# A change to a kernel

A Trainium2 kernel in raw Bass. Each change is traced through the code before it is run; then its result is given, and at the end why.

## The inputs

From the reference program:

~~~python
kernel_name = 'mk_metaformer_d1_conv_nchw512_r4_1ee51f'
~~~

The reference program's inputs, by name, type and shape:

~~~text
x: float32 [16, 128, 16, 16]
L0_conv_w_pw1: float32 [256, 128]
L0_conv_w_pw2: float32 [128, 256]
L0_conv_star_scale: float32 [1]
L0_conv_star_bias: float32 [1]
L0_conv_rw_fc1_w: float32 [64, 128, 1, 1]
L0_conv_rw_fc1_b: float32 [64]
L0_conv_rw_conv_w: float32 [64, 64, 1, 1]
L0_conv_rw_conv_b: float32 [64]
L0_conv_rw_fc2_w: float32 [1024, 64, 1, 1]
L0_conv_rw_fc2_b: float32 [1024]
L0_conv_sp_fc1_w: float32 [64, 128, 3, 3]
L0_conv_sp_fc1_b: float32 [64]
L0_conv_sp_fc2_w: float32 [1024, 64, 3, 3]
L0_conv_sp_fc2_b: float32 [1024]
L0_conv_complex_weights: float32 [16, 9, 4, 2]
L0_conv_spatial_weights: float32 [16, 16, 4]
L0_ffn_gate_w: float32 [8, 128]
L0_ffn_w1: float32 [8, 384, 128]
L0_ffn_w3: float32 [8, 384, 128]
L0_ffn_w2: float32 [8, 128, 384]
~~~

## The kernel

This version passes the check below. Parts that the changes do not touch are left out, as marked.

~~~python
from contextlib import ExitStack
import numpy as np
import concourse.bass as bass
from concourse import mybir
ALU = mybir.AluOpType
ACT = mybir.ActivationFunctionType
AX = mybir.AxisListType
F32 = mybir.dt.float32
F32R = mybir.dt.float32r
I32 = mybir.dt.int32
U32 = mybir.dt.uint32
ds = bass.ds
P = 128
DIM = 128
MED = 2 * DIM
NF = 4
SIZE = 16
FS = SIZE // 2 + 1
PIX = SIZE * SIZE
BATCH = 16
PAIRS = BATCH // 2
HALF = 64
TAPS = 9
PAD = SIZE + 2
NTOK = BATCH * PIX
TILES = NTOK // P
E = 8
HID = 384
HC = HID // P
SLOT_TILES = 2 * TILES + E
BUFS = 8
AHEAD = 5
LN_C_EPS = 1e-6
LN_T_EPS = 1e-5
def fourier_tables():
    h = np.arange(8)[:, None]
    w = np.arange(16)[None, :]
    forward = np.zeros((2, P, P), np.float64)
    inverse = np.zeros((2, P, P), np.float64)
    sel = np.zeros((2, 2, SIZE * FS, 2, P), np.float64)
    def at(ky, kx):
        return (ky % SIZE) * FS + kx
    for par in range(2):
        kys = range(par, SIZE, 2)
        full = [(ky, kx) for ky in kys for kx in range(1, 8)]
        full += [(ky, kx) for ky in kys if 0 < ky < 8 for kx in (0, 8)]
        real = [(ky, kx) for ky in kys if ky in (0, 8) for kx in (0, 8)]
        assert 2 * len(full) + len(real) == P
        for n, (ky, kx) in enumerate(full):
            th = (2 * np.pi / SIZE) * (ky * h + kx * w)
            re, im = n, n + 64
            forward[par, :, re] = np.cos(th).ravel()
            forward[par, :, im] = -np.sin(th).ravel()
            inverse[par, re] = 2 * np.cos(th).ravel() / PIX
            inverse[par, im] = -2 * np.sin(th).ravel() / PIX
            if kx in (0, 8):
                terms = [(at(ky, kx), 0.5, 0.5), (at(-ky, kx), 0.5, -0.5)]
            else:
                terms = [(at(ky, kx), 1.0, 1.0)]
            for b, cr, ci in terms:
                sel[0, 0, b, par, re] += cr
                sel[0, 0, b, par, im] += cr
                sel[1, 1, b, par, re] -= ci
                sel[1, 1, b, par, im] += ci
        for n, (ky, kx) in enumerate(real):
            row = (len(full) + n) if n < 2 else (64 + len(full) + n - 2)
            cs = np.cos((2 * np.pi / SIZE) * (ky * h + kx * w)).ravel()
            forward[par, :, row] = cs
            inverse[par, row] = cs / PIX
            sel[0, 0, at(ky, kx), par, row] = 1.0
    inverse = np.concatenate([inverse, inverse * np.array([1.0, -1.0])[:, None, None]], axis=2)
    sel = sel.transpose(2, 0, 1, 3, 4).reshape(SIZE * FS, 2, 4, P)
    return (forward.transpose(1, 0, 2).astype(np.float32), inverse.transpose(1, 0, 2).astype(np.float32),
            np.ascontiguousarray(sel.astype(np.float32)))
def wait_done(eng, sem, count):
    if isinstance(count, int) and count <= 0:
        return
    eng.wait_ge(sem, count)
def wait_apart(eng, sem, count):
    if not isinstance(count, int):
        count = eng.to_reg(count)
        eng.wait_ge(sem, 1)
    wait_done(eng, sem, count)
def pair_loop(eng, step):
    step(0, 0)
    step(1, 1)
    with eng.Fori(1, PAIRS // 2 - 1) as n:
        for u in range(2):
            step(n * 2 + u, u)
    step(PAIRS - 2, 0)
    step(PAIRS - 1, 1)
def filter_loop(eng, step):
    for i in range(3):
        step(i, i % 2)
    with eng.Fori(1, PAIRS // 2 - 1) as n:
        for k in range(2):
            step(n * 2 + 1 + k, 1 - k)
    step(PAIRS - 1, 1)
# ... lines 99 to 106 left out
def first(i):
    return isinstance(i, int) and i == 0
def last(i, n):
    return isinstance(i, int) and i == n - 1
def deferred(i):
    return isinstance(i, int) and i >= PAIRS - 2
def flat(ap):
    return ap.rearrange("p a n -> p (a n)")
def metaformer(nc, io):
    with ExitStack() as ctx:
        def sb(name, shape, dt=F32):
            return ctx.enter_context(nc.sbuf_tensor(name, shape, dt))
        tn_dram = nc.dram_tensor("tn_dram", (NTOK, DIM), F32).ap()
        y_dram = nc.dram_tensor("y_dram", (2 * NTOK + SLOT_TILES * P, DIM), F32).ap()
        ident = sb("ident", [P, P])
        fwd = sb("fwd", [P, 2, P])
        inv = sb("inv", [P, 2, PIX])
        sp1 = sb("sp1", [P, TAPS, HALF])
        rw1 = sb("rw1", [P, HALF])
        rwc = sb("rwc", [P, P])
        sp1_b = sb("sp1_b", [P, 1])
        rw1_b = sb("rw1_b", [P, 1])
        rwc_b = sb("rwc_b", [P, 1])
        route_b = sb("route_b", [P, 2 * NF * 2])
        wp1 = sb("wp1", [P, MED])
        wp2 = sb("wp2", [P, 2, DIM])
        star_s = sb("star_s", [P, 1])
        star_b = sb("star_b", [P, 1])
        gate = sb("gate", [P, P])
        cw_a = sb("cw_a", [P, NF, 2])
        cw_b = sb("cw_b", [SIZE * FS - P, NF, 2])
        coef = sb("coef", [P, 6, P], F32R)
        coef_hl = sb("coef_hl", [NF, 2, 4 * P + PIX], F32R)
        sw_rows = sb("sw_rows", [NF, PIX])
# ... lines 141 to 144 left out
        T = sb("T", [P, TILES, DIM])
# ... lines 146 to 156 left out
        s_all = sb("s_all", [P, PAIRS, SIZE, SIZE])
# ... lines 158 to 168 left out
        RS = sb("RS", [P, 2, 2, PAIRS, P], F32R)
# ... lines 170 to 172 left out
        spec = sb("spec", [P, 2, PAIRS, 512])
# ... lines 174 to 177 left out
        with nc.sbuf_tensor("star", [P, 2, PAIRS, 512], F32) as star, nc.sbuf_tensor("buf", [P, 8, 512], F32) as buf:
            pass
        w_lo = sb("w_lo", [P, 8192], F32R)
        w3_hi = sb("w3_hi", [P, E * HID], F32R)
        xgt_hl = sb("xgt_hl", [P, 2, 2, P], F32R)
        relu_x, sq_x = buf[:, 0:2, :], buf[:, 2:4, :]
        fold = [[buf[:, 4 + 2 * u + e, :] for e in range(2)] for u in range(2)]
        vt_c = [[buf[:, 2 * u + m, :] for m in range(2)] for u in range(2)]
        tnt = [buf[:, 4, :], buf[:, 5, :]]
        sp2 = shared[:, 0:5 * NF * MED].rearrange("p (t n) -> p t n", t=5)
        sel = s_all[:, 0:4].rearrange("p (a b) c d -> p a (b c d)", a=2)
        sel_b = s_all[0:SIZE * FS - P, 4:8].rearrange("p (a b) c d -> p a (b c d)", a=2)
        def area(tensor, first_col):
            at = [first_col]
            def take(n):
                a = tensor[:, at[0]:at[0] + n]
                at[0] += n
                assert at[0] <= tensor.shape[1]
                return a
            return take
        vb = area(shared[:, :], 0)
# ... lines 199 to 222 left out
        silu, hid, hidt = ([ff(HID), ff(HID)] for _ in range(3))
        w1_hl = (RS[:].rearrange("p c g b m -> p (c g b m)")[:, 0:E * HID], w_lo[:, 0:E * HID])
        w3_hl = (w3_hi[:, :], w_lo[:, E * HID:2 * E * HID])
        cc = area(star_area, 0)
        ya, yb = ([cc(512) for _ in range(4)] for _ in range(2))
        bank = [ctx.enter_context(nc.psum_tensor(f"bank{n}", [P, 512], F32)) for n in range(8)]
        ps_tr, ps_r, ps_pw, ps_x, ps_conv = bank[0], bank[1], bank[2:4], bank[4:6], bank[6:8]
        ps_w, ps_v, ps_y = bank[0:3], (bank[3:5], bank[5:7]), bank[7]
        ps_tot, ps_rank, ps_idx = bank[0], bank[1], bank[2]
        p_x, p_y, p_h1, p_h3, p_ht = bank[0], bank[1], bank[2:4], bank[4:6], bank[6:8]
        S = {n: ctx.enter_context(nc.semaphore(n)) for n in (
            "consts_in tab_in x_in0 x_in1 x_in2 x_in3 route_in w1_in w3_in w2_in w_hi w_lo pad_zero coef_zero mhalf_set coef_ps "
            "coef_hi coef_lo coef_in a_stats a_aggr a_eps a_rstd a_norm a_tr a_xc a_xp a_pw a_conv a_rw1 a_relu_s "
            "a_relu_r a_rw2 a_rsum a_rows a_relu a_sq a_star a_fold a_dft a_spec r_cols r_full r_taps r_mm "
            "r_log r_max r_sub r_exp r_sum r_rec r_norm r_tr r_hi r_lo r_rows b_w b_sw b_p b_cross b_u b_y "
            "b_vt b_vts b_w2 b_t b_stats b_aggr b_eps b_rstd b_norm b_tn0 b_tn1 b_tr b_tnt "
            "b_gate b_logit q_iota q_tri q_dve q_ready q_exp_done q_count q_ranks q_oh_ready q_oh_used q_idx_done "
            "q_tables g_idx s_idx f_tr f_xh f_xt f_h f_silu f_act f_ht f_hts f_y f_ys "
            "c_in0 c_in1 c_in2 c_in3 rs_zero k_zero w_zero r_cat c_sum c_done out_sent").split()}
        S.update({f"{n}{b}": ctx.enter_context(nc.semaphore(f"{n}{b}")) for n in ("g_x", "y_out") for b in range(BUFS)})
        def star_at(j, i):
            return flat(star[:, j, ds(i, 1), :])
        def spec_at(lo, hi, e, i):
            return flat(spec[lo:hi, e, ds(i, 1), :])
        def tokens(i):
            return T[:, ds(i * 4, 4), :]
        def routing_rows(eng, kind):
            eng.wait_ge(S["r_hi"], 1)
            eng.wait_ge(S["r_lo"], 1)
            eng.wait_ge(S["rs_zero"], 1)
            for r in range(4):
                row = 16 * (1 - kind) + 4 * r
                eng.dma_start(RS[row:row + 4].rearrange("f c g b m -> f (c g b) m").bitcast(F32),
                              r_hl[:, r % 2, kind, :].bitcast(F32)).then_inc(S["r_rows"], 16)
        block = ctx.enter_context(nc.Block())
        @block.sync
        def _(sp):
            x_tiles = io["x"].rearrange("(t p) c -> p t c", p=P)
            for c in range(4):
                sp.dma_start(T[:, 8 * c:8 * c + 8, :], x_tiles[:, 8 * c:8 * c + 8, :]).then_inc(S[f"x_in{c}"], 16)
                if c == 0:
                    for dst, name in ((ident, "ident"), (wp1, "wp1"), (sp1, "sp1"), (rw1, "rw1"), (fwd, "fwd")):
                        sp.dma_start(dst[:], io[name]).then_inc(S["consts_in"], 16)
                    for g in range(2):
                        for dst, name in ((sp1_b, "sp1_b"), (rw1_b, "rw1_b"), (rwc_b, "rwc_b")):
                            sp.dma_start(dst[HALF * g:HALF * g + HALF], io[name]).then_inc(S["consts_in"], 16)
                    sp.wait_ge(S["w_zero"], 3)
                    for g in range(2):
                        sp.dma_start(rwc[HALF * g:HALF * g + HALF, HALF * g:HALF * g + HALF], io["rwc"])\
                            .then_inc(S["consts_in"], 16)
                    for dst, name in ((star_s, "star_s"), (star_b, "star_b")):
                        sp.dma_start(dst[:, :], io[name].partition_broadcast(P)).then_inc(S["consts_in"], 16)
            for dst, name in ((inv, "inv"), (wp2, "wp2"), (route_b, "route_b"),
                              (sw_rows, "sw_rows"), (cw_a, "cw_a"), (cw_b, "cw_b")):
                sp.dma_start(dst[:], io[name]).then_inc(S["tab_in"], 16)
            sp.dma_start(gate[:, 0:E], io["gate"]).then_inc(S["tab_in"], 16)
            sp.dma_start(sel, io["sel_a"]).then_inc(S["tab_in"], 16)
            sp.dma_start(sel_b, io["sel_b"]).then_inc(S["tab_in"], 16)
            sp.dma_start(sp2[0:HALF, 0:5], io["sp2_even"]).then_inc(S["route_in"], 16)
            sp.dma_start(sp2[HALF:P, 0:4], io["sp2_odd"]).then_inc(S["route_in"], 16)
            for g in range(2):
                sp.dma_start(rw2[HALF * g:HALF * g + HALF], io["rw2"]).then_inc(S["route_in"], 16)
            sp.wait_ge(S["coef_zero"], 1)
            sp.wait_ge(S["coef_hi"], 2)
            sp.wait_ge(S["coef_lo"], 2)
            for r in range(4):
                sp.dma_start(coef[4 * r:4 * r + 4, 0:4, :].bitcast(F32), coef_hl[:, r // 2, 0:4 * P].rearrange(
                    "f (c k) -> f c k", c=4).bitcast(F32)).then_inc(S["coef_in"], 16)
                sp.dma_start(coef[16 + 4 * r:20 + 4 * r, 4:6, :].bitcast(F32), coef_hl[:, r // 2, 4 * P:4 * P + PIX].rearrange(
                    "f (c k) -> f c k", c=2).bitcast(F32)).then_inc(S["coef_in"], 16)
            routing_rows(sp, 0)
            def store_tn(i, u):
                sp.wait_ge(S["b_norm"], i + 1)
                sp.dma_start(tn_dram[ds(i * (4 * P), 4 * P), :].rearrange("(q p) d -> p q d", p=P),
                             xn[:, u, :, :]).then_inc(S[f"b_tn{u}"], 16)
            pair_loop(sp, store_tn)
            sp.wait_ge(S["b_u"], 2 * PAIRS)
            sp.dma_start(w1s, io["w1"]).then_inc(S["w1_in"], 16)
            sp.dma_start(w3s, io["w3"]).then_inc(S["w3_in"], 16)
            sp.wait_ge(S["b_cross"], 2 * PAIRS)
            sp.dma_start(w2s, io["w2"]).then_inc(S["w2_in"], 16)
            for b in range(BUFS):
                sp.wait_ge(S[f"y_out{b}"], 16 * (SLOT_TILES // BUFS))
            y_tok = y_dram[0:2 * NTOK, :].rearrange("(k t p) d -> k p t d", k=2, p=P)
            for i in range(PAIRS):
                u = i % 4
                wait_done(sp, S["c_done"], i - 3)
                sp.dma_start(ya[u].rearrange("p (t d) -> p t d", t=4), y_tok[0, :, 4 * i:4 * i + 4, :])\
                    .then_inc(S[f"c_in{u}"], 16)
                sp.dma_start(yb[u].rearrange("p (t d) -> p t d", t=4), y_tok[1, :, 4 * i:4 * i + 4, :])\
                    .then_inc(S[f"c_in{u}"], 16)
        @block.gpsimd
        def _(pool):
            pool.memset(rwc[:, :], 0.0).then_inc(S["w_zero"], 1)
            pool.memset(gate[:, :], 0.0).then_inc(S["w_zero"], 1)
            pool.memset(sp2[:, 4], 0.0).then_inc(S["w_zero"], 1)
            pool.memset(mhalf[:, :], -0.5).then_inc(S["mhalf_set"], 1)
            pool.memset(xp[:].rearrange("p u g a b -> p (u g a b)"), 0.0).then_inc(S["pad_zero"], 1)
            pool.memset(coef[:].rearrange("p c k -> p (c k)").bitcast(F32), 0.0).then_inc(S["coef_zero"], 1)
            pool.memset(ones[:, :], 1.0).then_inc(S["q_tri"], 1)
            pool.memset(tri[:, :], 1.0).then_inc(S["q_tri"], 1)
# ... lines 324 to 328 left out
            pool.memset(rw_k[:, :], 0.0).then_inc(S["k_zero"], 1)
            pool.wait_ge(S["mhalf_set"], 1)
            def inv_std(aggr, added, done, eps, i, u):
                wait_apart(pool, S[aggr], i + 1)
                pool.tensor_scalar(var_eps[:, u, :], mv[:, u, :, 1], eps, None, ALU.add).then_inc(S[added], 1)
                wait_apart(pool, S[added], i + 1)
                pool.tensor_tensor(rstd[:, u, :], var_eps[:, u, :], mhalf[:, :], ALU.pow).then_inc(S[done], 1)
            def border(i, u):
                wait_apart(pool, S["a_xc"], i + 1)
                wait_done(pool, S["a_conv"], i - 1)
                pool.tensor_copy(xp[:, u, :, 1:SIZE + 1, 1:SIZE + 1],
                                 xc[:, u, :].rearrange("p (g a b) -> p g a b", g=2, a=SIZE)).then_inc(S["a_xp"], 1)
            def fold_rows(i, u):
                pool.wait_ge(S["a_star"], i * 2 + 2)
                wait_done(pool, S["a_dft"], i * 2 - 2)
                pool.tensor_tensor(fold[u][0], star_at(0, i), star_at(1, i), ALU.add).then_inc(S["a_fold"], 1)
                pool.tensor_tensor(fold[u][1], star_at(0, i), star_at(1, i), ALU.subtract)\
                    .then_inc(S["a_fold"], 1)
            def phase_a(i, u):
                if not last(i, PAIRS):
                    inv_std("a_aggr", "a_eps", "a_rstd", LN_C_EPS, i + 1, 1 - u)
                if not deferred(i):
                    fold_rows(i, u)
                if not last(i, PAIRS):
                    border(i + 1, 1 - u)
            inv_std("a_aggr", "a_eps", "a_rstd", LN_C_EPS, 0, 0)
            pool.wait_ge(S["pad_zero"], 1)
            border(0, 0)
            pair_loop(pool, phase_a)
            fold_rows(PAIRS - 2, 0)
            fold_rows(PAIRS - 1, 1)
            def spatial(i, u):
                for j in range(2):
                    pool.wait_ge(S["b_sw"], i * 2 + j + 1)
                    wait_done(pool, S["b_vt"], i * 2 - 2)
                    pool.tensor_tensor(u_c[u][j], star_at(j, i), sw_c[j], ALU.mult).then_inc(S["b_u"], 1)
            def spectral(i, u):
                for e in range(2):
                    pool.wait_ge(S["b_cross"], i * 2 + e + 1)
                    wait_done(pool, S["b_vt"], i * 2 - 2)
                    pool.tensor_tensor(y_c[u][e], prod[e], cross[e], ALU.add).then_inc(S["b_y"], 1)
# ... lines 370 to 391 left out
            for n, (w, hl) in enumerate(((w1s, w1_hl), (w3s, w3_hl))):
                pool.wait_ge(S["w_hi"], n + 1)
                pool.tensor_tensor(hl[1], w, hl[0].bitcast(F32), ALU.subtract).then_inc(S["w_lo"], 1)
            pool.wait_ge(S["q_tables"], 1)
            for u in range(2):
# ... lines 397 to 405 left out
            def scatter(j, b):
                wait_apart(pool, S["f_ys"], j + 1)
                quad, col = b // 4, b % 4
                if col == 0:
                    pool.tensor_copy(idx_s[quad][:, :], idx_scatter[:, ds(j, 4)]).then_inc(S["s_idx"], 4)
                    wait_apart(pool, S["s_idx"], j + 4)
                pool.indirect_dma_start(y_dram, bass.IndirectOffsetOnAxis(ap=idx_s[quad][:, col:col + 1], axis=0),
                                        yo[b], None).then_inc(S[f"y_out{b}"], 16)
            for b in range(AHEAD):
                gather(b, b)
            def step(j, b):
                if not isinstance(j, int) or j + AHEAD < SLOT_TILES:
                    gather(j + AHEAD, (b + AHEAD) % BUFS)
                if not isinstance(j, int) or j >= 2:
                    scatter(j - 2, (b - 2) % BUFS)
            tile_loop(pool, step)
            scatter(SLOT_TILES - 2, BUFS - 2)
            scatter(SLOT_TILES - 1, BUFS - 1)
        @block.scalar
        def _(act):
            act.wait_ge(S["coef_ps"], 1)
            act.activation(coef_hl[:, 0, 0:4 * P], ps_conv[1][0:NF, :], ACT.Copy).then_inc(S["coef_hi"], 1)
            act.activation(coef_hl[:, 0, 4 * P:4 * P + PIX], sw_rows[:, :], ACT.Copy).then_inc(S["coef_hi"], 1)
            act.wait_ge(S["consts_in"], 16 * 15)
            def image(i, u):
                act.wait_ge(S["a_tr"], i + 1)
                wait_done(act, S["a_rw1"], i - 1)
                wait_done(act, S["a_xp"], i - 1)
                act.activation(xc[:, u, :], ps_tr[:, :], ACT.Copy).then_inc(S["a_xc"], 1)
            def star_relu(i):
                for j in range(2):
                    act.wait_ge(S["a_pw"], i * 2 + j + 1)
                    wait_done(act, S["a_sq"], i * 2 + j - 1)
                    act.activation(relu_x[:, j, :], ps_pw[j][:, :], ACT.Relu).then_inc(S["a_relu"], 1)
            def star_square(i):
                for j in range(2):
                    act.wait_ge(S["a_relu"], i * 2 + j + 1)
                    wait_done(act, S["a_star"], i * 2 + j - 1)
                    act.activation(sq_x[:, j, :], relu_x[:, j, :], ACT.Square).then_inc(S["a_sq"], 1)
            def phase_a(i, u):
                if not deferred(i):
                    star_relu(i)
                    star_square(i)
                act.wait_ge(S["a_conv"], i + 1)
                act.activation(s_all[:, ds(i, 1), :, :].rearrange("p o a b -> p (o a b)"), ps_conv[u][:, 0:PIX],
                               ACT.Relu, bias=sp1_b[:, 0:1]).then_inc(S["a_relu_s"], 1)
                act.wait_ge(S["a_rw1"], i + 1)
                act.activation(r1[:, :], ps_r[:, 0:PIX], ACT.Relu, bias=rw1_b[:, 0:1]).then_inc(S["a_relu_r"], 1)
                if not last(i, PAIRS):
                    image(i + 1, 1 - u)
                act.wait_ge(S["a_rw2"], i + 1)
                act.activation(r2[:, :], ps_r[:, 0:PIX], ACT.Relu, bias=rwc_b[:, 0:1],
                               accum_out=rsum[:, ds(i, 1)]).then_inc(S["a_rsum"], 1)
            image(0, 0)
            pair_loop(act, phase_a)
            star_relu(PAIRS - 2)
            star_square(PAIRS - 2)
            act.wait_ge(S["r_sub"], 1)
            lg_flat = lg[:].rearrange("p s f c b -> p (s f c b)")
            act.activation(lg_flat, lg_flat, ACT.Exp).then_inc(S["r_exp"], 1)
            star_relu(PAIRS - 1)
            act.wait_ge(S["r_tr"], 1)
            act.activation(r_hl[:, 0, :, :].rearrange("p s m -> p (s m)"), ps_tr[:, 0:2 * P], ACT.Copy)\
                .then_inc(S["r_hi"], 1)
            star_square(PAIRS - 1)
            routing_rows(act, 1)
            def spatial(i):
                for j in range(2):
                    act.wait_ge(S["b_w"], i * 6 + j + 1)
                    wait_done(act, S["b_u"], i * 2 + j - 1)
                    act.activation(sw_c[j], ps_w[j][:, :], ACT.Copy).then_inc(S["b_sw"], 1)
            def branch_copy(i, u, m):
                act.wait_ge(S["b_vt"], i * 2 + m + 1)
                wait_done(act, S["b_w2"], i - 1)
                act.activation(vt_c[u][m], ps_v[u][m][:, :], ACT.Copy).then_inc(S["b_vts"], 1)
            def gate_copy(i, u):
                act.wait_ge(S["b_tr"], i + 1)
                wait_done(act, S["b_gate"], i - 1)
                act.activation(tnt[u], ps_v[1 - u][0][:, :], ACT.Copy).then_inc(S["b_tnt"], 1)
            def phase_b(i, u):
                if not last(i, PAIRS):
# ... lines 487 to 497 left out
            for n, (w_in, w, hl) in enumerate((("w1_in", w1s, w1_hl), ("w3_in", w3s, w3_hl))):
# ... lines 499 to 501 left out
                else:
                    act.wait_ge(S["b_gate"], PAIRS)
                act.activation(hl[0], w, ACT.Copy).then_inc(S["w_hi"], 1)
            def x_high(j, u):
                act.wait_ge(S["f_tr"], j + 1)
                wait_done(act, S["f_h"], j - 1)
                act.activation(xgt[u][0], p_x[:, 0:P], ACT.Copy).then_inc(S["f_xh"], 1)
            def hidden_copy(j, u):
                act.wait_ge(S["f_ht"], j + 1)
                wait_done(act, S["f_y"], j - 1)
                act.activation(hidt[u], p_ht[u][:, 0:HID], ACT.Copy).then_inc(S["f_hts"], 1)
            def step(j, u):
                if not last(j, SLOT_TILES):
# ... lines 515 to 521 left out
            tile_loop(act, lambda j, b: step(j, b % 2))
            hidden_copy(SLOT_TILES - 1, 1)
            out_tiles = io["out"].rearrange("(t p) d -> p t d", p=P)
            for i in range(PAIRS):
                act.wait_ge(S["c_done"], i + 1)
                act.dma_start(out_tiles[:, 4 * i:4 * i + 4, :], T[:, 4 * i:4 * i + 4, :]).then_inc(S["out_sent"], 16)
            act.wait_ge(S["out_sent"], 16 * PAIRS)
        @block.tensor
        def _(pe):
            pe.wait_ge(S["tab_in"], 16 * 9)
            n = 0
            for part in range(2):
                for cw, table in ((cw_a, sel), (cw_b, sel_b)):
                    mm = pe.matmul(ps_conv[1][0:NF, :], cw[:, :, part], table[:, part, :], start=(n == 0), stop=(n == 3))
                    n += 1
            mm.then_inc(S["coef_ps"], 1)
            pe.wait_ge(S["consts_in"], 16 * 15)
            pe.wait_ge(S["coef_lo"], 2)
            def transposes(i, u):
                pe.wait_ge(S["a_norm"], i + 1)
                wait_done(pe, S["a_xc"], i)
                for t in range(4):
                    mm = pe.transpose(ps_tr[:, t * P:(t + 1) * P], xn[:, u, t, :], ident[:, :])
                mm.then_inc(S["a_tr"], 1)
            def star_matmul(i, u):
                pe.wait_ge(S["a_xc"], i + 1)
                for j in range(2):
                    wait_done(pe, S["a_relu"], i * 2 + j - 1)
                    for g in range(2):
                        mm = pe.matmul(ps_pw[j][:, g * MED:(g + 1) * MED],
                                       xc[:, u, (2 * g + j) * P:(2 * g + j + 1) * P], wp1[:, :], start=True, stop=True)
                    mm.then_inc(S["a_pw"], 1)
            def forward(i, u):
                for e in range(2):
                    pe.wait_ge(S["a_fold"], i * 2 + e + 1)
                    wait_done(pe, S["a_spec"], i * 2 + e - 1)
                    pe.matmul(ps_x[e][:, :], fwd[:, e, :], fold[u][e], start=True, stop=True).then_inc(S["a_dft"], 1)
            def phase_a(i, u):
                if not deferred(i):
                    star_matmul(i, u)
                wait_done(pe, S["a_relu_s"], i - 1)
                pe.wait_ge(S["a_xp"], i + 1)
                for t in range(TAPS):
                    for g in range(2):
                        mm = pe.matmul(ps_conv[u][HALF * g:HALF * g + HALF, 0:PIX], sp1[:, t, :],
                                       xp[:, u, g, t // 3:t // 3 + SIZE, t % 3:t % 3 + SIZE],
                                       start=(t == 0), stop=(t == TAPS - 1))
                mm.then_inc(S["a_conv"], 1)
                wait_done(pe, S["a_rsum"], i)
                for g in range(2):
                    mm = pe.matmul(ps_r[HALF * g:HALF * g + HALF, 0:PIX], rw1[:, :],
                                   xc[:, u, g * PIX:(g + 1) * PIX], start=True, stop=True)
                mm.then_inc(S["a_rw1"], 1)
                if not last(i, PAIRS):
                    transposes(i + 1, 1 - u)
                pe.wait_ge(S["a_relu_r"], i + 1)
                pe.matmul(ps_r[:, 0:PIX], rwc[:, :], r1[:, :], start=True, stop=True).then_inc(S["a_rw2"], 1)
                if not deferred(i):
                    forward(i, u)
            transposes(0, 0)
            pair_loop(pe, phase_a)
            star_matmul(PAIRS - 2, 0)
            pe.wait_ge(S["route_in"], 64)
            pe.wait_ge(S["w_zero"], 3)
            pe.wait_ge(S["r_cat"], 6)
            pe.wait_ge(S["a_xc"], PAIRS)
            pe.wait_ge(S["a_relu_s"], PAIRS)
            pe.wait_ge(S["a_rsum"], PAIRS)
            for k in range(2 * NF):
                block_k = slice(k % 4 * P, (k % 4 + 1) * P)
                for t in range(5):
                    pe.matmul(ps_conv[k // 4][:, block_k], sp2[:, t, k * P:(k + 1) * P], tap_k[:, t, :],
                              start=(t == 0), stop=(t == 4))
                mm = pe.matmul(bank[k // 4][:, block_k], rw2[:, k * P:(k + 1) * P], rw_k[:, :], start=True, stop=True)
            mm.then_inc(S["r_mm"], 1)
            star_matmul(PAIRS - 1, 1)
            forward(PAIRS - 2, 0)
            pe.wait_ge(S["r_norm"], 1)
            for s in range(2):
                mm = pe.transpose(ps_tr[:, s * P:(s + 1) * P], lg[:, s].rearrange("p f c b -> p (f c b)"),
                                  ident[:, :])
            mm.then_inc(S["r_tr"], 1)
            forward(PAIRS - 1, 1)
            pe.wait_ge(S["coef_in"], 16 * 8)
            pe.wait_ge(S["r_rows"], 16 * 8)
            pe.wait_ge(S["a_spec"], 2 * PAIRS)
            ring = (4, 5, 0, 2, 1, 3)
            def filters(i, order):
                free = ((("b_cross", i * 2 - 1),), (("b_p", i * 2),), (("b_cross", i * 2),),
                        (("b_sw", i * 2 + 1),), (("b_sw", i * 2 + 2),), (("b_p", i * 2 + 1),))
                for n in order:
                    for name, count in free[n]:
                        wait_done(pe, S[name], count)
                    pe.matmul(ps_w[n % 3][:, :], coef[:, ring[n], :],
                              RS[:, :, :, ds(i, 1), :].rearrange("r c g b m -> r g c (b m)"), start=True, stop=True)\
                        .then_inc(S["b_w"], 1)
            def branch(i, u, m):
                pe.wait_ge(S["b_u"], i * 2 + 2)
                if not isinstance(i, int) or i >= 3:
                    if m == 0:
                        pe.wait_ge(S["b_tnt"], i - 2)
                    else:
                        pe.wait_ge(S["b_logit"], i - 2)
                wait_done(pe, S["b_vts"], i * 2 - 3 + m)
                for g in range(2):
                    for j in range(2):
                        pe.matmul(ps_v[u][m][:, (2 * g + j) * P:(2 * g + j + 1) * P],
                                  u_c[u][j][:, g * MED + m * P:g * MED + (m + 1) * P], ident[:, :],
                                  start=(g == 0 and j == 0), stop=False)
                pe.wait_ge(S["b_y"], i * 2 + 2)
                for e in range(2):
                    for g in range(2):
                        mm = pe.matmul(ps_v[u][m][:, g * PIX:(g + 1) * PIX],
                                       y_c[u][e][:, g * MED + m * P:g * MED + (m + 1) * P], inv[:, e, :],
                                       start=False, stop=(e == 1 and g == 1))
                mm.then_inc(S["b_vt"], 1)
            def project(i, u):
                pe.wait_ge(S["b_vts"], i * 2 + 2)
                wait_done(pe, S["b_t"], i)
                for t in range(4):
                    for m in range(2):
                        mm = pe.matmul(ps_y[:, t * P:(t + 1) * P], vt_c[u][m][:, t * P:(t + 1) * P], wp2[:, m, :],
                                       start=(m == 0), stop=(m == 1))
                mm.then_inc(S["b_w2"], 1)
            def turn_tokens(i, u):
                pe.wait_ge(S["b_norm"], i + 1)
                wait_done(pe, S["b_vts"], min(2 * PAIRS, i * 2 + 4) if isinstance(i, int) else i * 2 + 4)
                for t in range(4):
                    mm = pe.transpose(ps_v[1 - u][0][:, t * P:(t + 1) * P], xn[:, u, t, :], ident[:, :])
                mm.then_inc(S["b_tr"], 1)
            def gating(i, u):
                pe.wait_ge(S["b_tnt"], i + 1)
                for t in range(4):
                    mm = pe.matmul(ps_v[1 - u][1][:, t * P:(t + 1) * P], tnt[u][:, t * P:(t + 1) * P], gate[:, :],
                                   start=True, stop=True)
                mm.then_inc(S["b_gate"], 1)
            def phase_b(i, u):
                lagging = not isinstance(i, int) or i >= 2
# ... lines 660 to 663 left out
                if not last(i, PAIRS):
                    filters(i + 1, (3, 4))
                branch(i, u, 0)
                if lagging:
                    turn_tokens(i - 2, u)
                if not last(i, PAIRS):
                    filters(i + 1, (5,))
                branch(i, u, 1)
                if lagging:
                    gating(i - 2, u)
            filters(0, range(6))
            filter_loop(pe, phase_b)
            project(PAIRS - 1, 1)
            for i in range(PAIRS - 2, PAIRS):
                turn_tokens(i, i % 2)
                gating(i, i % 2)
            pe.wait_ge(S["q_tri"], 3)
            pe.wait_ge(S["q_ready"], 2)
            counts = q_cnt.rearrange("p (t e) -> p e t", e=E)
            pe.matmul(ps_tot[:, 0:E * TILES], ones[:, :], counts, start=True, stop=True).then_inc(S["q_count"], 1)
            pe.matmul(ps_rank[:, 0:E * TILES], tri[:, :], counts, start=True, stop=True).then_inc(S["q_count"], 1)
            def place(n, b):
                pe.wait_ge(S["q_oh_ready"], n + 1)
                pe.matmul(ps_idx[:, 0:P], oh_s[b], oh_j[b], start=first(n), stop=last(n, 2 * TILES))\
                    .then_inc(S["q_oh_used"], 1)
# ... lines 689 to 693 left out
            for b in range(4):
                place(2 * TILES - 4 + b, b)
            pe.wait_ge(S["w_hi"], 2)
            pe.wait_ge(S["w_lo"], 2)
            pe.wait_ge(S["w2_in"], 16)
            pe.wait_ge(S["q_tables"], 1)
            def transpose_x(j, b):
                pe.wait_ge(S[f"g_x{b}"], (j - b) * (16 // BUFS) + 16)
                wait_done(pe, S["f_xt"], j)
                pe.transpose(p_x[:, 0:P], xg[b], ident[:, :]).then_inc(S["f_tr"], 1)
            def turn(j, u):
                pe.wait_ge(S["f_act"], j + 1)
                wait_done(pe, S["f_hts"], j - 1)
                for c in range(HC):
                    mm = pe.transpose(p_ht[u][:, c * P:(c + 1) * P], hid[u][:, c * P:(c + 1) * P], ident[:, :])
                mm.then_inc(S["f_ht"], 1)
            def experts_of(n):
                word = pe.value_load(tile_experts[0:1, ds(n, 1)], min_val=0, max_val=E ** BUFS - 1)
                return [(word // E ** k) % E for k in range(BUFS)]
            def down(j, u, e):
                pe.wait_ge(S["f_hts"], j + 1)
                wait_done(pe, S["f_ys"], j)
                for c in range(HC):
                    mm = pe.matmul(p_y[:, 0:DIM], hidt[u][:, c * P:(c + 1) * P], w2s[:, c, ds(e * DIM, DIM)],
                                   start=(c == 0), stop=(c == HC - 1))
                mm.then_inc(S["f_y"], 1)
            def step(j, b):
                u = b % 2
# ... lines 722 to 730 left out
                for n, (xs, ws) in enumerate(((0, 0), (0, 1), (1, 0))):
                    for psum, w_hl in ((p_h1[u], w1_hl), (p_h3[u], w3_hl)):
                        mm = pe.matmul(psum[:, 0:HID], xgt[u][xs], w_hl[ws][:, cols], start=(n == 0), stop=(n == 2))
                mm.then_inc(S["f_h"], 1)
                if not first(j):
                    turn(j - 1, 1 - u)
                if not isinstance(j, int) or j >= 2:
                    down(j - 2, u, held[b - 2] if b >= 2 else before[b])
            held, before = [], []
            transpose_x(0, 0)
            tile_loop(pe, step)
            turn(SLOT_TILES - 1, 1)
            down(SLOT_TILES - 2, 0, held[-2])
            down(SLOT_TILES - 1, 1, held[-1])
        @block.vector
        def _(dve):
            dve.wait_ge(S["coef_hi"], 2)
            dve.tensor_tensor(coef_hl[:, 1, 0:4 * P], ps_conv[1][0:NF, :], coef_hl[:, 0, 0:4 * P].bitcast(F32),
                              ALU.subtract).then_inc(S["coef_lo"], 1)
            dve.tensor_tensor(coef_hl[:, 1, 4 * P:4 * P + PIX], sw_rows[:, :],
                              coef_hl[:, 0, 4 * P:4 * P + PIX].bitcast(F32), ALU.subtract).then_inc(S["coef_lo"], 1)
            def stats(ph, i, u):
                for t in range(4):
                    op = dve.bn_stats(st6[:, u, t, :], flat(T[:, ds(i * 4 + t, 1), :]))
                op.then_inc(S[ph + "_stats"], 1)
                wait_apart(dve, S[ph + "_stats"], i + 1)
                for t in range(4):
                    op = dve.bn_aggr(mv[:, u, t, :], st6[:, u, t, :])
                op.then_inc(S[ph + "_aggr"], 1)
            def normalise(ph, i, u):
                dve.wait_ge(S[ph + "_rstd"], i + 1)
                for t in range(4):
                    op = dve.tensor_scalar(xn[:, u, t, :], flat(T[:, ds(i * 4 + t, 1), :]), mv[:, u, t, 0:1],
                                           rstd[:, u, t:t + 1], ALU.subtract, ALU.mult)
                op.then_inc(S[ph + "_norm"], 1)
            def star_scale(i):
                for j in range(2):
                    dve.wait_ge(S["a_sq"], i * 2 + j + 1)
                    dve.tensor_scalar(star_at(j, i), sq_x[:, j, :], star_s[:, 0:1], star_b[:, 0:1], ALU.mult, ALU.add)\
                        .then_inc(S["a_star"], 1)
            def spectrum_copy(i):
                for e in range(2):
                    dve.wait_ge(S["a_dft"], i * 2 + e + 1)
                    dve.tensor_copy(spec_at(0, P, e, i), ps_x[e][:, :]).then_inc(S["a_spec"], 1)
            def phase_a(i, u):
                if isinstance(i, int) and i == 1:
                    for c in range(1, 4):
                        dve.wait_ge(S[f"x_in{c}"], 16)
                if not last(i, PAIRS):
                    stats("a", i + 1, 1 - u)
                if not deferred(i):
                    star_scale(i)
                if not last(i, PAIRS):
                    wait_done(dve, S["a_tr"], i)
                    normalise("a", i + 1, 1 - u)
                dve.wait_ge(S["a_relu_s"], i + 1)
                dve.tensor_reduce(rows[:, 1, ds(i, 1), :].rearrange("p o a -> p (o a)"),
                                  s_all[:, ds(i, 1), :, :].rearrange("p o a b -> p (o a) b"), AX.X, ALU.add)\
                    .then_inc(S["a_rows"], 1)
                if not deferred(i):
                    spectrum_copy(i)
            dve.wait_ge(S["x_in0"], 16)
            dve.wait_ge(S["consts_in"], 16 * 15)
            stats("a", 0, 0)
            normalise("a", 0, 0)
            pair_loop(dve, phase_a)
            dve.wait_ge(S["a_rows"], PAIRS)
            dve.tensor_tensor(rows[:, 0], rows[:, 1], s_all[:, :, :, SIZE - 1], ALU.subtract).then_inc(S["r_cols"], 1)
            dve.tensor_tensor(rows[:, 2], rows[:, 1], s_all[:, :, :, 0], ALU.subtract).then_inc(S["r_cols"], 1)
            dve.wait_ge(S["r_cols"], 2)
            dve.tensor_reduce(tap_sum[:, 1], rows[:], AX.X, ALU.add).then_inc(S["r_full"], 1)
            dve.wait_ge(S["r_full"], 1)
            dve.tensor_tensor(tap_sum[:, 0], tap_sum[:, 1], rows[:, :, :, SIZE - 1], ALU.subtract)\
                .then_inc(S["r_taps"], 1)
            dve.tensor_tensor(tap_sum[:, 2], tap_sum[:, 1], rows[:, :, :, 0], ALU.subtract).then_inc(S["r_taps"], 1)
            dve.wait_ge(S["r_taps"], 2)
            dve.wait_ge(S["a_rsum"], PAIRS)
            dve.wait_ge(S["k_zero"], 2)
            taps = tap_sum[:].rearrange("p y x b -> p (y x) b")
            for g in range(2):
                half, cols = slice(HALF * g, HALF * g + HALF), slice(PAIRS * g, PAIRS * g + PAIRS)
                dve.tensor_copy(tap_k[0:HALF, 0:5, cols], taps[half, 0:TAPS:2, :]).then_inc(S["r_cat"], 1)
                dve.tensor_copy(tap_k[HALF:P, 0:4, cols], taps[half, 1:TAPS:2, :]).then_inc(S["r_cat"], 1)
                dve.tensor_copy(rw_k[half, cols], rsum[half, :]).then_inc(S["r_cat"], 1)
            star_scale(PAIRS - 2)
            dve.wait_ge(S["tab_in"], 16 * 9)
            dve.wait_ge(S["r_mm"], 1)
            for s, banks in ((0, ps_conv), (1, bank[0:2])):
                for h in range(2):
                    dve.scalar_tensor_tensor(
                        out=lg[:, s].rearrange("p f c b -> p (f c) b")[:, 4 * h:4 * h + 4],
                        in0=banks[h][:, :].rearrange("p (k n) -> p k n", k=4)[:, :, 0:BATCH], scalar=1.0 / PIX,
                        in1=route_b[:, 8 * s + 4 * h:8 * s + 4 * h + 4].unsqueeze(2).to_broadcast([P, 4, BATCH]),
                        op0=ALU.mult, op1=ALU.add).then_inc(S["r_log"], 1)
            lg_f = lg[:].rearrange("p s f c b -> p s f (c b)")
# ... lines 826 to 862 left out
            def normalise_tokens(i, u):
                wait_done(dve, S[f"b_tn{u}"], i * 8 - 8 * u)
                wait_done(dve, S["b_tr"], i - 1)
                normalise("b", i, u)
            def logit_copy(i, u):
                dve.wait_ge(S["b_gate"], i + 1)
                dve.tensor_copy(logits[:, ds(i * 4, 4), :],
                                ps_v[1 - u][1][:, :].rearrange("p (t e) -> p t e", t=4)[:, :, 0:E])\
                    .then_inc(S["b_logit"], 1)
# ... lines 872 to 890 left out
            def then(op):
                done[0] += 1
                op.then_inc(S["q_dve"], 1)
                dve.wait_ge(S["q_dve"], done[0])
            def by_tile(a):
                return a.rearrange("p (t e) -> p t e", e=E)
            def over_experts(a):
                return a.unsqueeze(2).to_broadcast([P, TILES, E])
# ... lines 899 to 901 left out
            for k in range(2):
# ... lines 903 to 907 left out
                if k == 0:
                    then(dve.scalar_tensor_tensor(out=by_tile(q_l2), in0=by_tile(q_oh[0]), scalar=-3.0e38, in1=source,
                                                  op0=ALU.mult, op1=ALU.add))
                    source = by_tile(q_l2)
            dve.tensor_tensor(q_diff, q_m[1], q_m[0], ALU.subtract).then_inc(S["q_ready"], 1)
            dve.tensor_tensor(q_cnt, q_oh[0], q_oh[1], ALU.add).then_inc(S["q_ready"], 1)
            dve.wait_ge(S["q_exp_done"], 1)
# ... lines 915 to 944 left out
            def one_hot(n, b):
                wait_done(dve, S["q_oh_used"], n - 3)
                dve.tensor_scalar(oh_s[b], q_row, q_low[:, ds(n, 1)], None, ALU.is_equal)
                dve.tensor_scalar(oh_j[b], q_row, q_high[:, ds(n, 1)], q_id1[:, ds(n, 1)], ALU.is_equal, ALU.mult)\
                    .then_inc(S["q_oh_ready"], 1)
# ... lines 950 to 972 left out
            def x_low(j, u):
                dve.wait_ge(S["f_xh"], j + 1)
                wait_done(dve, S["f_h"], j - 1)
                dve.tensor_tensor(xgt[u][1], p_x[:, 0:P], xgt[u][0].bitcast(F32), ALU.subtract).then_inc(S["f_xt"], 1)
            def y_copy(j, b):
                dve.wait_ge(S["f_y"], j + 1)
                wait_done(dve, S[f"y_out{b}"], (j - b) * (16 // BUFS))
                dve.tensor_copy(yo[b], p_y[:, 0:DIM]).then_inc(S["f_ys"], 1)
# ... lines 981 to 1011 left out
    forward, inverse, sel = fourier_tables()
    cw = L0_conv_complex_weights.reshape(SIZE * FS, NF, 2)
# ... lines 1014 to 1038 left out
def kernel(**inputs):
# ... lines 1040 to 1043 left out
    io = {k: nc.dram_tensor(f"in_{k}", a.shape, mybir.dt.from_np(a.dtype), kind="ExternalInput").ap()
          for k, a in arrays.items()}
    io["out"] = nc.dram_tensor("out", (NTOK, DIM), F32, kind="ExternalOutput").ap()
# ... lines 1047 to 1051 left out
~~~

## The check

Each version is built for the chip and then run in the instruction-level simulator with its race detector on. The run must end, and the outputs must be finite and agree with the reference within bounds. A version can fail by a data race, a semaphore race, a deadlock, NaN or inf, wrong values, a read of memory that it has not written, or a refusal by the build. The simulator fills memory that was never written with NaN and refuses most reads of bytes that still belong to an earlier tile.

## Change 1, to the kernel above

~~~diff
--- before.py
+++ after.py
@@ -30,6 +30,7 @@
 SLOT_TILES = 2 * TILES + E
 BUFS = 8
 AHEAD = 5
+X_CHUNKS = (0, 4, 12, 20, TILES)
 LN_C_EPS = 1e-6
 LN_T_EPS = 1e-5
 def fourier_tables():
@@ -185,8 +186,7 @@
         vt_c = [[buf[:, 2 * u + m, :] for m in range(2)] for u in range(2)]
         tnt = [buf[:, 4, :], buf[:, 5, :]]
         sp2 = shared[:, 0:5 * NF * MED].rearrange("p (t n) -> p t n", t=5)
-        sel = s_all[:, 0:4].rearrange("p (a b) c d -> p a (b c d)", a=2)
-        sel_b = s_all[0:SIZE * FS - P, 4:8].rearrange("p (a b) c d -> p a (b c d)", a=2)
+        sel, sel_b = spec[:, 0, PAIRS - 2:PAIRS, :], spec[0:SIZE * FS - P, 1, PAIRS - 2:PAIRS, :]
         def area(tensor, first_col):
             at = [first_col]
             def take(n):
@@ -231,7 +231,7 @@
         ps_tot, ps_rank, ps_idx = bank[0], bank[1], bank[2]
         p_x, p_y, p_h1, p_h3, p_ht = bank[0], bank[1], bank[2:4], bank[4:6], bank[6:8]
         S = {n: ctx.enter_context(nc.semaphore(n)) for n in (
-            "consts_in tab_in x_in0 x_in1 x_in2 x_in3 route_in w1_in w3_in w2_in w_hi w_lo pad_zero coef_zero mhalf_set coef_ps "
+            "ident_in consts_in tab_in x_in0 x_in1 x_in2 x_in3 route_in w1_in w3_in w2_in w_hi w_lo pad_zero coef_zero mhalf_set coef_ps "
             "coef_hi coef_lo coef_in a_stats a_aggr a_eps a_rstd a_norm a_tr a_xc a_xp a_pw a_conv a_rw1 a_relu_s "
             "a_relu_r a_rw2 a_rsum a_rows a_relu a_sq a_star a_fold a_dft a_spec r_cols r_full r_taps r_mm "
             "r_log r_max r_sub r_exp r_sum r_rec r_norm r_tr r_hi r_lo r_rows b_w b_sw b_p b_cross b_u b_y "
@@ -254,24 +254,17 @@
                 row = 16 * (1 - kind) + 4 * r
                 eng.dma_start(RS[row:row + 4].rearrange("f c g b m -> f (c g b) m").bitcast(F32),
                               r_hl[:, r % 2, kind, :].bitcast(F32)).then_inc(S["r_rows"], 16)
+        CONSTS = 16 * 14
         block = ctx.enter_context(nc.Block())
         @block.sync
         def _(sp):
             x_tiles = io["x"].rearrange("(t p) c -> p t c", p=P)
+            consts = ((), ((wp1, "wp1"), (sp1, "sp1")), ((fwd, "fwd"),), ())
             for c in range(4):
-                sp.dma_start(T[:, 8 * c:8 * c + 8, :], x_tiles[:, 8 * c:8 * c + 8, :]).then_inc(S[f"x_in{c}"], 16)
-                if c == 0:
-                    for dst, name in ((ident, "ident"), (wp1, "wp1"), (sp1, "sp1"), (rw1, "rw1"), (fwd, "fwd")):
-                        sp.dma_start(dst[:], io[name]).then_inc(S["consts_in"], 16)
-                    for g in range(2):
-                        for dst, name in ((sp1_b, "sp1_b"), (rw1_b, "rw1_b"), (rwc_b, "rwc_b")):
-                            sp.dma_start(dst[HALF * g:HALF * g + HALF], io[name]).then_inc(S["consts_in"], 16)
-                    sp.wait_ge(S["w_zero"], 3)
-                    for g in range(2):
-                        sp.dma_start(rwc[HALF * g:HALF * g + HALF, HALF * g:HALF * g + HALF], io["rwc"])\
-                            .then_inc(S["consts_in"], 16)
-                    for dst, name in ((star_s, "star_s"), (star_b, "star_b")):
-                        sp.dma_start(dst[:, :], io[name].partition_broadcast(P)).then_inc(S["consts_in"], 16)
+                for dst, name in consts[c]:
+                    sp.dma_start(dst[:], io[name]).then_inc(S["consts_in"], 16)
+                t = X_CHUNKS[c]
+                sp.dma_start(T[:, t:X_CHUNKS[c + 1], :], x_tiles[:, t:X_CHUNKS[c + 1], :]).then_inc(S[f"x_in{c}"], 16)
             for dst, name in ((inv, "inv"), (wp2, "wp2"), (route_b, "route_b"),
                               (sw_rows, "sw_rows"), (cw_a, "cw_a"), (cw_b, "cw_b")):
                 sp.dma_start(dst[:], io[name]).then_inc(S["tab_in"], 16)
@@ -423,10 +416,17 @@
             scatter(SLOT_TILES - 1, BUFS - 1)
         @block.scalar
         def _(act):
-            act.wait_ge(S["coef_ps"], 1)
-            act.activation(coef_hl[:, 0, 0:4 * P], ps_conv[1][0:NF, :], ACT.Copy).then_inc(S["coef_hi"], 1)
-            act.activation(coef_hl[:, 0, 4 * P:4 * P + PIX], sw_rows[:, :], ACT.Copy).then_inc(S["coef_hi"], 1)
-            act.wait_ge(S["consts_in"], 16 * 15)
+            act.dma_start(ident[:, :], io["ident"]).then_inc(S["ident_in"], 16)
+            act.dma_start(rw1[:, :], io["rw1"]).then_inc(S["consts_in"], 16)
+            for dst, name in ((star_s, "star_s"), (star_b, "star_b")):
+                act.dma_start(dst[:, :], io[name].partition_broadcast(P)).then_inc(S["consts_in"], 16)
+            for g in range(2):
+                for dst, name in ((sp1_b, "sp1_b"), (rw1_b, "rw1_b"), (rwc_b, "rwc_b")):
+                    act.dma_start(dst[HALF * g:HALF * g + HALF], io[name]).then_inc(S["consts_in"], 16)
+            act.wait_ge(S["w_zero"], 3)
+            for g in range(2):
+                act.dma_start(rwc[HALF * g:HALF * g + HALF, HALF * g:HALF * g + HALF], io["rwc"])\
+                    .then_inc(S["consts_in"], 16)
             def image(i, u):
                 act.wait_ge(S["a_tr"], i + 1)
                 wait_done(act, S["a_rw1"], i - 1)
@@ -457,9 +457,13 @@
                 act.activation(r2[:, :], ps_r[:, 0:PIX], ACT.Relu, bias=rwc_b[:, 0:1],
                                accum_out=rsum[:, ds(i, 1)]).then_inc(S["a_rsum"], 1)
             image(0, 0)
+            act.wait_ge(S["consts_in"], CONSTS)
             pair_loop(act, phase_a)
             star_relu(PAIRS - 2)
             star_square(PAIRS - 2)
+            act.wait_ge(S["coef_ps"], 1)
+            act.activation(coef_hl[:, 0, 0:4 * P], ps_x[0][0:NF, :], ACT.Copy).then_inc(S["coef_hi"], 1)
+            act.activation(coef_hl[:, 0, 4 * P:4 * P + PIX], sw_rows[:, :], ACT.Copy).then_inc(S["coef_hi"], 1)
             act.wait_ge(S["r_sub"], 1)
             lg_flat = lg[:].rearrange("p s f c b -> p (s f c b)")
             act.activation(lg_flat, lg_flat, ACT.Exp).then_inc(S["r_exp"], 1)
@@ -467,8 +471,8 @@
             act.wait_ge(S["r_tr"], 1)
             act.activation(r_hl[:, 0, :, :].rearrange("p s m -> p (s m)"), ps_tr[:, 0:2 * P], ACT.Copy)\
                 .then_inc(S["r_hi"], 1)
+            routing_rows(act, 1)
             star_square(PAIRS - 1)
-            routing_rows(act, 1)
             def spatial(i):
                 for j in range(2):
                     act.wait_ge(S["b_w"], i * 6 + j + 1)
@@ -528,15 +532,7 @@
             act.wait_ge(S["out_sent"], 16 * PAIRS)
         @block.tensor
         def _(pe):
-            pe.wait_ge(S["tab_in"], 16 * 9)
-            n = 0
-            for part in range(2):
-                for cw, table in ((cw_a, sel), (cw_b, sel_b)):
-                    mm = pe.matmul(ps_conv[1][0:NF, :], cw[:, :, part], table[:, part, :], start=(n == 0), stop=(n == 3))
-                    n += 1
-            mm.then_inc(S["coef_ps"], 1)
-            pe.wait_ge(S["consts_in"], 16 * 15)
-            pe.wait_ge(S["coef_lo"], 2)
+            pe.wait_ge(S["ident_in"], 16)
             def transposes(i, u):
                 pe.wait_ge(S["a_norm"], i + 1)
                 wait_done(pe, S["a_xc"], i)
@@ -579,8 +575,17 @@
                 if not deferred(i):
                     forward(i, u)
             transposes(0, 0)
+            pe.wait_ge(S["consts_in"], CONSTS)
             pair_loop(pe, phase_a)
             star_matmul(PAIRS - 2, 0)
+            pe.wait_ge(S["tab_in"], 16 * 9)
+            pe.wait_ge(S["a_spec"], 2 * (PAIRS - 2))
+            n = 0
+            for part in range(2):
+                for cw, table in ((cw_a, sel), (cw_b, sel_b)):
+                    mm = pe.matmul(ps_x[0][0:NF, :], cw[:, :, part], table[:, part, :], start=(n == 0), stop=(n == 3))
+                    n += 1
+            mm.then_inc(S["coef_ps"], 1)
             pe.wait_ge(S["route_in"], 64)
             pe.wait_ge(S["w_zero"], 3)
             pe.wait_ge(S["r_cat"], 6)
@@ -595,6 +600,7 @@
                 mm = pe.matmul(bank[k // 4][:, block_k], rw2[:, k * P:(k + 1) * P], rw_k[:, :], start=True, stop=True)
             mm.then_inc(S["r_mm"], 1)
             star_matmul(PAIRS - 1, 1)
+            pe.wait_ge(S["coef_lo"], 2)
             forward(PAIRS - 2, 0)
             pe.wait_ge(S["r_norm"], 1)
             for s in range(2):
@@ -744,11 +750,6 @@
             down(SLOT_TILES - 1, 1, held[-1])
         @block.vector
         def _(dve):
-            dve.wait_ge(S["coef_hi"], 2)
-            dve.tensor_tensor(coef_hl[:, 1, 0:4 * P], ps_conv[1][0:NF, :], coef_hl[:, 0, 0:4 * P].bitcast(F32),
-                              ALU.subtract).then_inc(S["coef_lo"], 1)
-            dve.tensor_tensor(coef_hl[:, 1, 4 * P:4 * P + PIX], sw_rows[:, :],
-                              coef_hl[:, 0, 4 * P:4 * P + PIX].bitcast(F32), ALU.subtract).then_inc(S["coef_lo"], 1)
             def stats(ph, i, u):
                 for t in range(4):
                     op = dve.bn_stats(st6[:, u, t, :], flat(T[:, ds(i * 4 + t, 1), :]))
@@ -773,8 +774,8 @@
                     dve.wait_ge(S["a_dft"], i * 2 + e + 1)
                     dve.tensor_copy(spec_at(0, P, e, i), ps_x[e][:, :]).then_inc(S["a_spec"], 1)
             def phase_a(i, u):
-                if isinstance(i, int) and i == 1:
-                    for c in range(1, 4):
+                if isinstance(i, int) and i < 2:
+                    for c in ((1,), (2, 3))[i]:
                         dve.wait_ge(S[f"x_in{c}"], 16)
                 if not last(i, PAIRS):
                     stats("a", i + 1, 1 - u)
@@ -790,9 +791,9 @@
                 if not deferred(i):
                     spectrum_copy(i)
             dve.wait_ge(S["x_in0"], 16)
-            dve.wait_ge(S["consts_in"], 16 * 15)
             stats("a", 0, 0)
             normalise("a", 0, 0)
+            dve.wait_ge(S["consts_in"], CONSTS)
             pair_loop(dve, phase_a)
             dve.wait_ge(S["a_rows"], PAIRS)
             dve.tensor_tensor(rows[:, 0], rows[:, 1], s_all[:, :, :, SIZE - 1], ALU.subtract).then_inc(S["r_cols"], 1)
@@ -813,6 +814,11 @@
                 dve.tensor_copy(tap_k[HALF:P, 0:4, cols], taps[half, 1:TAPS:2, :]).then_inc(S["r_cat"], 1)
                 dve.tensor_copy(rw_k[half, cols], rsum[half, :]).then_inc(S["r_cat"], 1)
             star_scale(PAIRS - 2)
+            dve.wait_ge(S["coef_hi"], 2)
+            dve.tensor_tensor(coef_hl[:, 1, 0:4 * P], ps_x[0][0:NF, :], coef_hl[:, 0, 0:4 * P].bitcast(F32),
+                              ALU.subtract).then_inc(S["coef_lo"], 1)
+            dve.tensor_tensor(coef_hl[:, 1, 4 * P:4 * P + PIX], sw_rows[:, :],
+                              coef_hl[:, 0, 4 * P:4 * P + PIX].bitcast(F32), ALU.subtract).then_inc(S["coef_lo"], 1)
             dve.wait_ge(S["tab_in"], 16 * 9)
             dve.wait_ge(S["r_mm"], 1)
             for s, banks in ((0, ps_conv), (1, bank[0:2])):
~~~

### Trace

**1. The diff, hunk by hunk.**
- `X_CHUNKS = (0, 4, 12, 20, TILES)`: new tile bounds for the four loads of `T`.
- `sel`, `sel_b`: moved from `s_all` to pairs 6 and 7 of `spec`.
- Semaphore `ident_in` added; `CONSTS = 16 * 14`.
- `sync`: keeps `wp1`, `sp1`, `fwd` and chunked `x`; loses the other constants and `sp.wait_ge(S["w_zero"], 3)`.
- `scalar`: gains 12 DMAs (`ident`, `rw1`, `star_s`, `star_b`, six biases, two `rwc`) and the `w_zero` wait. The coefficient copies move after `star_square(PAIRS - 2)` and read `ps_x[0]` (bank 4). `routing_rows(act, 1)` moves before `star_square(PAIRS - 1)`.
- `tensor`: waits `ident_in` first, `CONSTS` after `transposes(0, 0)`; the coefficient matmuls move after `star_matmul(PAIRS - 2, 0)` and write bank 4; the `coef_lo` wait now precedes `forward(PAIRS - 2, 0)`.
- `vector`: the `coef_lo` subtractions move after `star_scale(PAIRS - 2)`; the `x_in` waits are split over i = 0 and i = 1; the constants wait follows `normalise("a", 0, 0)`.

**2. Constant count.** Do the DMAs add to 14? `sync` issues `wp1`, `sp1`, `fwd`: 3. `scalar` issues `rw1` (1), the star scalars (2), the biases (6) and `rwc` (2): 11. The total of 224 equals `16 * 14`. All waits on `consts_in` ask for the full total, so no partial count is trusted. `ident` has its own 16 on `ident_in`. The count closes.

**3. Chunks of `T`.** `stats("a", 0, 0)` reads tiles 0 to 3, loaded under `x_in0`. At i = 0, `((1,), (2, 3))[i]` waits `x_in1` (tiles 4 to 11) before `stats("a", 1, 1)` reads 4 to 7. At i = 1 it waits `x_in2` and `x_in3`, tiles 12 to 31, before `stats` of pair 2 reads 8 to 11. A middle trip, i = 4, reads tiles 20 to 23 for pair 5, and the last call reads 28 to 31. All have landed.

**4. Early use of constants.** Which work precedes the `CONSTS` waits? `transposes(0, 0)` reads `xn` and `ident`, closed by `pe.wait_ge(S["ident_in"], 16)`. `image(0, 0)` is a copy without a bias operand taken from the new loads. On `vector`, `stats` and `normalise` read `T`, `st6`, `mv` and `rstd` only. The first readers of `rw1`, the biases, `wp1` and `star_s` lie inside `pair_loop`, behind `CONSTS` on each engine.

**5. Tables inside `spec`.** `spec` is `[P, 2, 8, 512]`, so `spec[:, 0, 6:8, :]` is `[P, 2, 512]`, the shape of the former view; `table[:, part, :]` gives 512 columns, one bank. `sel_b` takes 16 partitions. Are they overwritten early? `spectrum_copy` in `pair_loop` is skipped for i >= 6, so it writes pairs 0 to 5. A copy for pair 6 must wait `a_dft` >= 13, raised by `forward(PAIRS - 2, 0)`, which follows the table matmuls and `coef_lo`. The tables survive until read. The matmuls wait `tab_in` >= 144; the DMAs number 6 + 1 + 2 = 9, so 144 is full arrival.

**6. Bank 4.** `pe.wait_ge(S["a_spec"], 2 * (PAIRS - 2))` is 12, meaning both spectrum copies of pairs 0 to 5 are complete. The four matmuls then write rows 0 to 3, with `start` on the first only. `scalar` reads after `coef_ps`; `vector` reads after `coef_hi` >= 2, so the two readers do not collide. `forward(PAIRS - 2, 0)` rewrites bank 4 after `coef_lo` >= 2. No collision exists here. `sw_rows` is covered for both readers through `tab_in`, `coef_ps` and `coef_hi`.

**7. Does the new coefficient position lock?** `scalar` reaches `coef_ps` after `star_square(6)`, whose `a_pw` comes from `star_matmul(6)`, ahead of the coefficient matmuls. `vector` raises `r_cat` before `star_scale(6)` and before its `coef_hi` wait, so the router matmuls can proceed. `star_matmul(7)` needs `a_relu` 13 and 14, both raised before `scalar` waits for `coef_ps`. Then `coef_lo` arrives. No cycle shows.

**8. `routing_rows(act, 1)` before `star_square(PAIRS - 1)`.** It waits `r_hi`, `r_lo` and `rs_zero`. Would `vector` need `a_sq` of pair 7 before raising `r_lo`? The lines at 826 to 862 are left out, so the position of `star_scale(PAIRS - 1)` relative to `r_lo` cannot be read. On `tensor`, `forward(PAIRS - 1, 1)` comes after `r_tr`, so that engine adds no cycle. The question stays open and carries no verdict.

**9. The removed `w_zero` wait.** Which later `sync` instructions relied on it? Pool issues:
`pool.memset(rwc[:, :], 0.0)`, `pool.memset(gate[:, :], 0.0)`, `pool.memset(sp2[:, 4], 0.0)`, each raising `w_zero` by 1.
The `rwc` DMAs now follow `act.wait_ge(S["w_zero"], 3)` on `scalar`, so they are ordered. Two other destinations overlap memsets:
- `sp.dma_start(gate[:, 0:E], io["gate"])` writes columns 0 to 7 of a tensor whose 128 columns are all memset.
- `sp.dma_start(sp2[0:HALF, 0:5], io["sp2_even"])` includes slice 4 on partitions 0 to 63, which `sp2[:, 4]` also covers.

Previously `sp.wait_ge(S["w_zero"], 3)` stood earlier in the `sync` program and ordered both. Is any replacement wait present? The new `sync` stream runs through three constants, four `x` chunks, six tables, then `gate`, `sel`, `sel_b`, `sp2` and `rw2`. Its first wait is `sp.wait_ge(S["coef_zero"], 1)`, after every one of those DMAs. No earlier instruction on `sync` waits on Pool.

**10. Could another path order these writes?** The `w_zero` wait on `scalar` delays only what `scalar` issues. `pe.wait_ge(S["w_zero"], 3)` before the router matmuls, together with `route_in` >= 64, orders both writes before the read, but not the writes with each other. The same holds for `gate`: `tab_in` and `w_zero` are consumed downstream. The Trainium skill, on DMA ordering, gives the completion semaphore as the ordering available to the author and has the issuing engine wait before a dependent DMA; time spent in preceding transfers is no such order. So memset and DMA on `gate[:, 0:E]` are two unordered writes to the same SBUF bytes. If the memset landed last, the gate weights would be zero.

**11. Weighing.** The unordered pair on `gate` is missing an edge on every schedule, starts in the opening part of the kernel, and is followed by a second such pair on `sp2[0:HALF, 4]`. The possible cycle of step 8 rests on unseen lines and would come much later. Values may well be right in time order, since the memsets are early, but a detector that works from semaphore edges should report the write pair. The forecast is a data race between Pool's memset of `gate` and the `sync` DMA into it.

Verdict before the run: it fails with a data race (chance of passing: 7 in 100).

### Result

The version failed with a data race.

~~~text
RaceCondition: Single-core race (core 0)
WRITE(gate) without proper synchronization with prior op WRITE(gate) which is Pool instruction #6, but this WRITE is only synchronized with Pool instructions through #4. The current op is SDMA packets on HWDGE queue of SP (qSPDynamicHW) engines 0,1,2,3,4,5,6,7,8,9,10,11,12,13,14,15 (#13 on engine 0).
Prior Instruction I-163 :  PL Memset out=[dt.float32@gate_set:[[128, 128], [1, 128]]] mode=Const constant=0  update:S[w_zero]++1
Current Instruction I-65 :  SP DMACopy out=[dt.float32@gate_set:[[128, 128], [1, 8]]] in=[dt.float32@in_gate_set:[[8, 128], [1, 8]]] queue=qSPDynamicHW mode=Copy oob_is_err=True cce_op=AluOpType.bypass single_packet=False ant_dge_precooked=True  update:S[tab_in]+=16
~~~

## Trying a fix

Steps 9 and 10 found it: Pool instruction #6 is the memset of gate (I-163), the DMA is I-65, and SP is synchronized with Pool only through #4. SP must wait for w_zero 3 before the gate DMA; placed there, the wait also covers the sp2 DMAs.

~~~diff
--- before.py
+++ after.py
@@ -269,4 +269,5 @@
                               (sw_rows, "sw_rows"), (cw_a, "cw_a"), (cw_b, "cw_b")):
                 sp.dma_start(dst[:], io[name]).then_inc(S["tab_in"], 16)
+            sp.wait_ge(S["w_zero"], 3)
             sp.dma_start(gate[:, 0:E], io["gate"]).then_inc(S["tab_in"], 16)
             sp.dma_start(sel, io["sel_a"]).then_inc(S["tab_in"], 16)
~~~

The three w_zero increments come from Pool's first three memsets, which wait for nothing, so the new wait cannot lock. It orders the gate memset and the sp2[:, 4] memset before the sync DMAs to those bytes, and no DMA count changes. The remaining risk is step 8: if the left-out vector lines need star_square(PAIRS - 1) before raising r_lo, the moved routing_rows(act, 1) deadlocks. The order of r_hi and r_lo makes that less likely than a pass. Chance of passing: 83 in 100.

The patched version passed the check.

The patched version passed, so the `gate` race is gone and the order of step 8 does not lock; it was not run on a chip. The patch cures the fault. It orders slightly more than it must: `sel`, `sel_b` and `rw2`, issued behind `gate`, now also wait for the memsets but need no such order. The wait could stand after the `sel_b` load, if the `gate` load moved there too. The edge for `sp2` was not tested alone.

## Why change 1 failed

The deciding rule is that two writes to the same bytes from different engines need a semaphore edge; the Trainium skill's architecture page calls unsynchronised concurrent access to the same memory a real hazard. Before the change, the wait ahead of the `rwc` loads also guarded every later load in the `sync` program. A chip supplies no such order: if the memset lands last, the gate weights become zero. The early memset makes the right order likely, not certain.

The trace in hindsight. The forecast was right, by the real cause. Steps 9 and 10 decided it, and both hold. Recounted: 3 + 11 = 14 constants, 9 `tab_in` loads, `a_spec` 12, `a_relu` 13 and 14. The second pair, `sp2[:, 4]` against the `sp2_even` load, is not in the patched version, since the restored wait precedes that load on SP; the message does not report it. Step 8 rested on left-out lines and gave no verdict. The patched version keeps `routing_rows(act, 1)` before `star_square(PAIRS - 1)` and ends, so that order does not lock there.

To carry over. When a block of loads moves to another engine and takes its wait along, list every later instruction on the old engine, and every one ordered through it, that reads or writes bytes which that wait guarded, such as a load into part of a zeroed tensor, and find the semaphore edge each still has.
